# Multi-stage block: expert-routed LoRA projection, memory read, state-space convolution, masked feed-forward

A Trainium2 kernel in raw Bass, and a series of changes to it. Each change is traced through the code, then its result is given.

The kernel works on 2048 tokens in four groups of 512, held in `OUT`, and then runs a feed-forward part in seven chunks of the inner dimension. SP streams weights through four staging buffers; ACT writes the fp16 high half of most operands and the vector engine most of the low halves, and the PE combines them with three matmuls per product, as in `mm3`. The pool engine prepares the state-space parameters one counted step at a time. Results gather in the eight banks of `PS`, from which ACT and the vector engine read them out. Named semaphores with counted waits order every hand-over between engines.

## The inputs

The reference program's inputs, by name, type and shape:

~~~text
x: float32 [32, 64, 1024]
itok_B_0_7: int32 [32]
itok_B_78_3631: int32 [32]
L0_cond_W: float32 [1024, 1024]
L0_cond_Wr: float32 [8, 1024]
L0_cond_A: float32 [8, 16, 1024]
L0_cond_B: float32 [8, 1024, 16]
L0_ffn_Wq: float32 [64, 1024]
L0_ffn_Wr: float32 [48, 64]
L0_ffn_aux_keys: float32 [256, 64]
L0_ffn_aux_values: float32 [256, 1024]
L0_ffn_Wvd: float32 [64, 1024]
L0_ffn_Wvu: float32 [1024, 64]
L0_ffn_Wu1: float32 [256, 1024]
L0_ffn_bu1: float32 [256]
L0_ffn_Wu2: float32 [1, 256]
L0_ffn_bu2: float32 [1]
L0_ffn_gate_w1: float32 []
L0_ffn_gate_bias: float32 []
L0_ffn_log_rel: float32 [256]
L1_cond_log_dt: float32 [64]
L1_cond_C: float32 [64, 64, 2]
L1_cond_log_A_real: float32 [64, 64]
L1_cond_A_imag: float32 [64, 64]
L1_cond_D: float32 [64]
L1_ffn_c1_w: float32 [16, 1024]
L1_ffn_c2_w: float32 [3584, 16]
L1_ffn_w1: float32 [3584, 1024]
L1_ffn_w2t: float32 [3584, 1024]
~~~

## The kernel

This version passes the check below. Parts that the changes do not touch are left out, as marked.

~~~python
from contextlib import ExitStack
import numpy as np
import concourse.bass as bass
from concourse import mybir
F32 = mybir.dt.float32
F16 = mybir.dt.float16
I32 = mybir.dt.int32
ALU = mybir.AluOpType
ACT = mybir.ActivationFunctionType
AX_X = mybir.AxisListType.X
P = 128
B, H, L = 32, 64, 1024
TOK = B * H
KT = L // P
GT = 512
NG = TOK // GT
TPG = GT // P
BPT = P // H
HPG = H // NG
NE, RK = 8, 16
BOT, RD, NS = 64, 48, 256
UH = 256
SN = 64
TA, TB = 32, 32
RANK, INTER, BLK = 16, 3584, 64
IT = INTER // P
CI = 4
NC = IT // CI
RING = 6
BODY = 3
PAIR = 2 * P
STEP = 2
NT = TOK // P
SPC = NT // STEP
ST = STEP * P
OP = KT // 2
KROWS = L + P
RB = 32
C1R = 80
S_W = 64.0
S_R = 16.0
TWO_PI = 6.283185
LN2_HI, LN2_LO = 0.693359375, -2.12194440e-4
MAGIC = 12582912.0
BIG = 1.0e30
C_TB, C_TA, C_POS, C_EXP, C_PHA, C_PHB, C_SGN, C_ONE, C_E64, C_ID = 0, 32, 64, 72, 80, 81, 82, 83, 84, 85
C_N = C_ID + P
K_REL = C_N
K_SCAL = K_REL + NS
K_BU1, K_WU2 = K_SCAL + 3, K_SCAL + 5
K_MODE = K_WU2 + 2
K_N = K_MODE + 5 * H
# ... lines 53 to 67 left out
    def __init__(self, region, words):
        self.region, self.words, self.at = region, words, 0
# ... lines 70 to 84 left out
def build(nc, xT, WT, WrT, AT, BT, WqT, Wr, Wr2T, keysT, valuesT, WvdT, WvuT, Wu1T, packed, Dh, c1P, c2T, w1L, w2, ids,
          lens, out):
    with ExitStack() as ctx:
        def sem(name):
            return ctx.enter_context(nc.semaphore(name))
        OUT = ctx.enter_context(nc.sbuf_tensor("OUT", [P, KT, TOK], F32))
        XF = ctx.enter_context(nc.sbuf_tensor("XF", [P, KT * TOK], F32))
        WORDS = 20440
        AR = ctx.enter_context(nc.sbuf_tensor("AR", [P, WORDS], F32))
        PS = ctx.enter_context(nc.psum_tensor("PS", [P, 8, 512], F32))
        PSH = PS[:, :, :].bitcast(F16)
        kp = [nc.dram_tensor(n, (H, KROWS), F16).ap() for n in ("taps_hi", "taps_lo")]
# ... lines 97 to 130 left out
        MK = a.take([2 * NS])
        AV = a.take([2, 2 * BOT])
        SA = a.take([2 * NS])
# ... lines 134 to 231 left out
        s_str = sem("token_sums_read")
        s_rexp = sem("state_exp_small")
        s_dsm = sem("state_reciprocal")
        s_ph = sem("state_phases_ready")
# ... lines 236 to 241 left out
        s_dve = sem("vector_step")
        s_pool = sem("pool_step")
        s_one = sem("query_ones_set")
        s_wvu = sem("Wvu_loaded")
# ... lines 246 to 296 left out
        START = 4
# ... lines 298 to 311 left out
        NPC = len(pieces)
        N_A = 2
        XP = KT // 2
        BANK0 = [2, 3, 5, 6, 7, 2, 3, 2]
        WIDE = 5
        X1_BANK = [4, 6, 7]
        DVE_LO = (0, 3, 6)
        assert KT - 1 not in DVE_LO
        def h_bank(o, is_first):
            return BANK0[o] if is_first else 2 + o % 2
        def staged(n, shape):
            s = stage[n % 4][:, 0:int(np.prod(shape))]
            return s.rearrange("p (a b) -> p a b", a=shape[0]) if len(shape) == 2 else s
        def head_of(x, h, n):
            v = x.rearrange("p k (b h) -> p k h b", h=H)
            return v[:, :, bass.ds(h, n), :] if n > 1 else v[:, :, bass.ds(h, 1), :].rearrange("p k c b -> p k (c b)")
        def tok(g):
            return bass.ds(g * GT, GT)
        idv = ids.rearrange("(t c) -> c t", c=BPT)
        small_loads = [(cst, packed), (Dall[TA - 1:TA, :], Dh)]
        small_loads += [(ids_i[H * i:H * i + H, :], idv[i].partition_broadcast(H)) for i in range(BPT)]
        vT = OUT[:, :, (NG - 1) * GT:(NG - 1) * GT + NS]
        spare = OUT[:, :, NG * GT - NS:NG * GT]
        fold_keys, fold_rk = spare[0:BOT, 0, :], spare[0:RD, 1, :]
        fold_wr, fold_wr2 = spare[0:RD, 2, 0:BOT], spare[0:BOT, 3, 0:RD]
        vdT = [spare[:, 4 + k // 4, BOT * (k % 4):BOT * (k % 4) + BOT] for k in range(KT)]
        small_loads += [(len0_i, lens.partition_broadcast(P))]
        NSM = len(small_loads)
# ... lines 340 to 342 left out
        NSF = len(small_loads)
        w1v = w1L.rearrange("t p c -> (t p) c")
        def w1_source(pair, q):
            return w1v[bass.ds(pair * P, P), q * 512:q * 512 + 512]
        def w2_source(it, half):
            return w2[bass.ds(it * P, P), half * 512:half * 512 + 512]
        def as4(x):
            return x.rearrange("p (k i) -> p k i", k=4)
        N_C1, N_W1, N_C2, N_W2 = 2, 2 + 2 * CI, 2 + 2 * CI + 8, 2 + 2 * CI + 8 + 6
        CPC = INTER // 8
# ... lines 353 to 355 left out
            def w1_pair(which):
                slot = W1_SLOTS[(phase + 1) % BODY][which]
                return [(1, w1_source((s + 1) * (CI // 2) + which, q), slot * KT * PAIR + q * 512) for q in range(4)]
            def w2_half(c, tile, half):
                slot = (CI * (phase + c) + tile) % RING
                return (2, w2_source((s + c) * CI + tile, half), slot * L + half * 512)
# ... lines 362 to 368 left out
        def first(n):
            return isinstance(n, int) and n == 0
        w2_first = [(0, 0), (0, 1), (1, 0), (1, 1), (2, 0), (3, 0)]
        PPC = 16
        AT_STEP = [((0, 1), (), (), ()), ((), (), (2,), (3,)), ((), (), (4,), (5,)), ((), (), (6,), (7,)),
                   ((), (), (8,), (9,)), ((), (), (), ()), ((), (10,), (11,), (12, 13)), ((), (), (), (14, 15))]
        def w1_flat(part):
            return w1r[part].rearrange("p a b c -> p (a b c)")
        def ring_slot(part, ring, at):
            flat = w1_flat(part) if ring == 1 else w2r[part].rearrange("p a b -> p (a b)")
            return flat[:, at:at + 512]
        POOL_DEN, POOL_HALF = 31, 34
        PREV = 5
        KST_FIRST, KST_GROUP = 32, 32 * HPG
        def tap_rows(i, g, hh):
            src = kp[i][bass.ds(g * HPG + hh, 1), 0:L]
            return bass.AP(tensor=src.tensor, offset=src.offset, ap=[[TB, TA], [1, TB]])
        block = ctx.enter_context(nc.Block())
        @block.sync
        def _(sp):
            xv = xT.rearrange("(k p) t -> p k t", p=P)
            ov = out.rearrange("(k p) t -> p k t", p=P)
            for n, (hi, lo, src, shape, _) in enumerate(pieces):
                if n == N_A:
                    for k in range(0, KT, 2):
                        sp.dma_start(OUT[:, k:k + 2, 0:GT], xv[:, k:k + 2, 0:GT]).then_inc(s_xp[k // 2], 16)
                if n >= 4:
                    sp.wait_ge(s_shi, n - 3)
                    sp.wait_ge(s_slo, n - 3)
                sp.dma_start(staged(n, shape), src).then_inc(s_stage[n % 4], 16)
                if n == N_A + 3:
                    for dst, fold_src in small_loads[NSM:]:
                        sp.dma_start(dst, fold_src, allow_slow_non_contiguous=True).then_inc(s_fold, 16)
# ... lines 402 to 406 left out
            with sp.Fori(0, NG - 1) as g:
                sp.wait_ge(s_xh, XP + g)
                sp.dma_start(OUT[:, :, tok(g + 1)], xv[:, :, tok(g + 1)]).then_inc(s_x, 16)
                sp.wait_ge(s_kc, START + 2 * g + 2)
                for i in range(2):
# ... lines 412 to 425 left out
            def toeplitz(h, i):
                for j in range(2):
                    src = kp[j][bass.ds(h, 1), 0:L]
                    src = bass.AP(tensor=src.tensor, offset=src.offset, ap=[[1, P], [1, L]])
                    sp.dma_start(toep[i][j], src).then_inc(s_tp[i], 16)
            def piece(n, par, dst, src, first=False):
                if not first:
                    sp.wait_ge(s_fhi, n - 1)
                    sp.wait_ge(s_flo, n - 1)
                sp.dma_start(dst, src).then_inc(s_fst[par], 16)
# ... lines 436 to 440 left out
            def heads(q, pieces_of):
                for i in range(8):
                    if i in (0, 4):
                        pieces_of(q, i // 4)
                    sp.wait_ge(s_cv, 8 * q + i + 1)
                    toeplitz(8 * q + 4 + i, i % 4)
            def w1_piece(q, par):
                src = w1L[0:1, 0:P, 0:512]
                at = (q // 2) * (P * KT * PAIR) + (2 * (q % 2) + par) * 512
                src = bass.AP(tensor=src.tensor, offset=src.offset + at, ap=[[KT * PAIR, P], [1, 512]])
                piece(N_C1 + 2 * q + par, par, fst[par], src)
            def c2_piece(q, par):
                piece(N_W1 + 2 * (q - 4) + par, par, fst[par][0:C1R, 0:CPC],
                      c2T[:, bass.ds((2 * (q - 4) + par) * CPC, CPC)])
# ... lines 455 to 465 left out
            def chunk(s, phase, last=False):
                for j, (_, src, _) in enumerate(chunk_pieces(s, phase, last)):
                    piece(N_W2 + PPC * s + j, j % 2, fst[j % 2], src)
# ... lines 469 to 473 left out
            for j in range(SPC):
                w = 4 if j < SPC - 1 else 2
                for o in range(0, KT, w):
                    sp.wait_ge(s_oa, START + OP * (SPC * (NC - 1) + j) + (o + w) // 2)
                    sp.dma_start(ov[:, o:o + w, j * ST:j * ST + ST], OUT[:, o:o + w, j * ST:j * ST + ST]).then_inc(s_out, 16)
                    stores += 1
            sp.wait_ge(s_out, 16 * stores)
        @block.tensor
        def _(pe):
            def mm3(dst, lhs, rhs, k, n, more=False):
                (lh, ll), (rh, rl) = lhs, rhs
                pe.matmul(dst, lh, rh, start=(k == 0), stop=False)
                pe.matmul(dst, lh, rl, start=False, stop=False)
                return pe.matmul(dst, ll, rh, start=False, stop=(k == n - 1 and not more))
            tiles = []
            def fold():
                pe.wait_ge(s_fold, 16 * (NSF - NSM))
                pe.matmul(PS[0:RD, 4, 0:NS], fold_wr2, fold_keys, start=True, stop=True).then_inc(s_pre, 1)
                for n in range(2):
                    for k in range(KT):
                        mm = pe.matmul(PS[:, 4, NS + BOT * n:NS + BOT * n + BOT], vT[:, k, n * P:n * P + P], vdT[k],
                                       start=(k == 0), stop=(k == KT - 1))
                mm.then_inc(s_pre, 1)
            def fold_router():
                pe.wait_ge(s_gTs, 1)
                pe.matmul(PS[0:BOT, 4, 0:NS], fold_wr, fold_rk, start=True, stop=True).then_inc(s_pre, 1)
# ... lines 500 to 514 left out
            def group(g, is_first=False):
                def x_split(k):
                    if is_first and k % 2 == 0:
                        pe.wait_ge(s_xh, k // 2 + 1)
                        pe.wait_ge(s_xl, k // 2 + 1)
                def base(o, ks=range(KT)):
                    for k in ks:
                        mm3(PS[:, h_bank(o, is_first), :], [w[:, k, o * P:o * P + P] for w in Wsp],
                            [x[:, k, :] for x in xsp], k, KT, more=True)
                def lora(o):
                    dst = PS[:, h_bank(o, is_first), :]
                    (bh, bl), (gh, gl_) = [w[:, o * P:o * P + P] for w in Bsp], hgsp
                    pe.matmul(dst, bh, gh, start=False, stop=False)
                    pe.matmul(dst, bh, gl_, start=False, stop=False)
                    pe.matmul(dst, bl, gh, start=False, stop=True).then_inc(s_base, 1)
                def logits():
                    for t in range(TPG):
                        for k in range(KT):
                            mm = mm3(PS[:, 0, NE * t:NE * t + NE], [x[:, k, t * P:t * P + P] for x in xsp],
                                     [w[:, k, :] for w in Rsp], k, KT)
                    mm.then_inc(s_lg, 1)
                def down(ks=range(KT)):
                    for k in ks:
                        mm = mm3(PS[:, 1, :], [w[:, k, :] for w in Asp], [x[:, k, :] for x in xsp], k, KT)
                    if k == KT - 1:
                        mm.then_inc(s_ha, 1)
                def turn_gates():
                    pe.wait_ge(s_gx, g + 1)
                    for t in range(TPG):
                        mm = pe.transpose(PS[:, 4, t * P:t * P + P], Gx[:, t * P:t * P + P], ident)
                    mm.then_inc(s_gT, 1)
                if is_first:
                    pe.wait_ge(s_shi, N_A)
                    pe.wait_ge(s_slo, N_A)
                    for k in range(KT):
                        x_split(k)
                        down([k])
                    logits()
                    pe.wait_ge(s_nk, 1)
                    tiles.extend(nc.values_load_multi_w_load_instructions(
                        nk_i[0:1, :], engines=(mybir.EngineType.PE,), min_val=2, max_val=KT)[1])
                    for k in range(KT):
                        pe.wait_ge(s_shi, N_A + k + 1)
                        pe.wait_ge(s_slo, N_A + k + 1)
                        for o in range(WIDE):
                            base(o, [k])
                        if k == 5:
                            fold()
                    pe.wait_ge(s_shi, NPC)
                    pe.wait_ge(s_slo, NPC)
                    pe.wait_ge(s_prev, 4)
                    turn_gates()
                    pe.wait_ge(s_hgh, g + 1)
                    pe.wait_ge(s_hgl, g + 1)
                    for o in range(WIDE):
                        lora(o)
                    fold_router()
                    for o in range(WIDE, KT):
                        pe.wait_ge(s_hev, START + max(i for i in range(o) if BANK0[i] == BANK0[o]) + 1)
                        base(o)
                        lora(o)
                else:
                    pe.wait_ge(s_xh, XP + g)
                    pe.wait_ge(s_xl, XP + g)
                    logits()
                    pe.wait_ge(s_scr, START + TPG * g)
                    down()
                    for o in range(KT):
                        pe.wait_ge(s_hev, START + KT * g + o - 1)
                        base(o)
                        if o == 0:
                            turn_gates()
                            continue
                        if o == 1:
# ... lines 589 to 610 left out
                def scores(t):
                    pe.wait_ge(s_scr, START + TPG * g + t - 1)
                    pe.matmul(PS[:, 1 + 3 * (t % 2), :], qT[0:BOT, t * P:t * P + P], MK[0:BOT, :],
                              start=True, stop=True).then_inc(s_sc, 1)
# ... lines 615 to 678 left out
            def rank_product(g):
                pe.wait_ge(s_a1l, START + g - 1)
                for k in range(KT):
                    mm = mm3(PS[0:C1R, 6 + g % 2, :], [w[:, k, :] for w in c1s], [y[:, k, g * GT:g * GT + GT] for y in fsp], k, KT)
                mm.then_inc(s_a1, 1)
            rank_product(0)
            rank_product(1)
            def inter(n, s, j, t):
                if not first(n):
                    pe.wait_ge(s_mk, STEP * n + t - 1)
                T = STEP * j + t
                pe.matmul(PS[:, t, :], a1s[:, T * P:T * P + P], c2s[:, bass.ds(s * CI * P, CI * P)],
                          start=True, stop=True).then_inc(s_in, 1)
            def hidden(n, phase, j, t):
# ... lines 693 to 696 left out
                def operands(k):
                    if isinstance(k, int):
                        y = [x[:, k, T * P:T * P + P] for x in fsp]
                        return y, [w[:, a_:b_ + 1:b_ - a_, k, :] for w in w1r]
                    y = [x[:, bass.ds(k, 1), T * P:T * P + P].rearrange("p a b -> p (a b)") for x in fsp]
                    return y, [w[:, a_:b_ + 1:b_ - a_, bass.ds(k, 1), :].rearrange("p s a b -> p s (a b)") for w in w1r]
                (yh, yl), (wh, wl) = operands(0)
                pe.matmul(dst, yh, wh, start=True, stop=False)
                pe.matmul(dst, yh, wl, start=False, stop=False)
                with pe.Fori(1, tiles[T]) as k:
                    (kh, kl), (vh, vl) = operands(k)
                    pe.matmul(dst, kh, vh, start=False, stop=False)
# ... lines 709 to 761 left out
                                pe.wait_ge(s_fhi, N_W2 + PPC * s + 14)
                                pe.wait_ge(s_flo, N_W2 + PPC * s + 14)
                            hidden(n + 1, nphase, nj, o)
                        if more and o in (4, 5):
                            turn(n + 1, o - 4)
            with pe.Fori(0, NC - BODY, BODY) as s:
                for j in range(BODY):
                    chunk(s + j, j)
            chunk(NC - 1, (NC - 1) % BODY, last=True)
        @block.scalar
        def _(act):
            act.wait_ge(s_pz, 2)
            for dst, src in small_loads[:NSM]:
                act.dma_start(dst, src, allow_slow_non_contiguous=True).then_inc(s_small, 16)
            def hi_piece(n):
                hi, _, _, shape, scale = pieces[n]
                act.wait_ge(s_stage[n % 4], 16 * (n // 4 + 1))
                act.activation(hi, staged(n, shape), ACT.Copy, scale=scale).then_inc(s_shi, 1)
            def folded():
                act.wait_ge(s_pre, 2)
                act.activation(fold_rk, PS[0:RD, 4, 0:NS], ACT.Copy).then_inc(s_prev, 1)
                act.activation(MK[0:BOT, NS:2 * NS], fold_keys, ACT.Copy, scale=BOT ** -0.5).then_inc(s_prev, 1)
                for i in range(2):
                    act.activation(AV[:, :, BOT * i:BOT * i + BOT], PS[:, 4, NS:NS + 2 * BOT].rearrange("p (n c) -> p n c", n=2),
                                   ACT.Copy).then_inc(s_prev, 1)
            hi_piece(0)
            hi_piece(1)
            for n in range(N_A, NPC):
                if n == N_A:
                    for k in range(0, KT, 2):
                        act.wait_ge(s_xp[k // 2], 16)
                        act.activation(xsp[0][:, k:k + 2, :], OUT[:, k:k + 2, 0:GT], ACT.Copy).then_inc(s_xh, 1)
                hi_piece(n)
                if n == N_A + KT - 2:
                    act.wait_ge(s_pool, POOL_HALF)
                    act.activation(t_[1], t_[1], ACT.Sin, scale=TWO_PI).then_inc(s_rexp, 1)
                    act.activation(t_[2], t_[2], ACT.Sin, scale=TWO_PI / 2).then_inc(s_rexp, 1)
            folded()
            def turned_memory(g, half):
                act.wait_ge(s_eT, 2 * g + half + 1)
                act.activation(eT[:, :, half * 2 * P:half * 2 * P + 2 * P].rearrange("p n (t c) -> p n t c", t=2),
                               PS[:, 6, :].rearrange("p (t n c) -> p n t c", t=2, n=2), ACT.Copy).then_inc(s_eTs, 1)
            def reading(g):
                act.wait_ge(s_z, g + 1)
                act.activation(z_all[:, bass.ds(g * GT, GT)], PS[:, 7, :], ACT.Copy).then_inc(s_zc, 1)
            def group(g, is_first=False, last=False):
                act.wait_ge(s_d, g + 1)
                act.activation(gs[:, 3, :], gs[:, 2, :], ACT.Exp).then_inc(s_ex, 1)
                act.wait_ge(s_gT, g + 1)
                act.activation(gTs, PS[:, 4, :], ACT.Copy).then_inc(s_gTs, 1)
                act.wait_ge(s_hg, g + 1)
                act.activation(hgsp[0], hg32, ACT.Copy).then_inc(s_hgh, 1)
                for o in range(KT):
                    act.wait_ge(s_base, KT * g + o + 1)
                    act.wait_ge(s_oadd, START + KT * g + o - 1)
                    act.wait_ge(s_sq, START + 2 * (KT * g + o - 1))
                    act.activation(h32[:, o % 2, :], PS[:, h_bank(o, is_first), :], ACT.Copy, scale=1.0 / S_W).then_inc(s_hev, 1)
                    act.wait_ge(s_hev, START + KT * g + o + 1)
                    act.activation(hsp[0][:, o, :], h32[:, o % 2, :], ACT.Copy).then_inc(s_hh, 1)
                    if not is_first and o in (2, 3):
                        turned_memory(g - 1, o - 2)
                    if not is_first and o == 5:
                        reading(g - 1)
                    if is_first and o == 4:
                        act.wait_ge(s_pre, 3)
                        act.activation(MK[0:BOT, 0:NS], PS[0:BOT, 4, 0:NS], ACT.Copy, scale=RD ** -0.5).then_inc(s_prev, 1)
                    if o == (KT - 1 if is_first else 4):
                        act.wait_ge(s_ph, g + 1)
                        for i in range(3):
                            act.activation(ph[i], ph[i], ACT.Sin, scale=TWO_PI).then_inc(s_phd, 1)
                        for i in range(2):
                            act.activation(mg[i], mg[i], ACT.Exp).then_inc(s_phd, 1)
                if not last:
                    act.wait_ge(s_x, 16 * g + 16)
                    act.activation(xsp[0], OUT[:, :, tok(g + 1)], ACT.Copy).then_inc(s_xh, 1)
                act.wait_ge(s_q, g + 1)
                act.activation(qT[0:BOT + 1, :], PS[0:BOT + 1, 5, :], ACT.Copy).then_inc(s_qT, 1)
# ... lines 839 to 857 left out
            act.wait_ge(s_wvu, 32)
            act.activation(wvu[0], wvu32, ACT.Copy, scale=S_W).then_inc(s_wh, 1)
            act.wait_ge(s_un, 1)
            act.activation(gate[:, 7, :], gate[:, 6, :], ACT.Sigmoid, bias=scal[:, 2:3], scale=scal[:, 1:2]).then_inc(s_sg, 1)
            def high_memory(g):
                act.wait_ge(s_zg, g + 1)
                act.activation(zsp[:, bass.ds(g, 1), :].rearrange("p a t -> p (a t)"), z_all[:, bass.ds(g * GT, GT)],
                               ACT.Copy).then_inc(s_zh, 1)
            high_memory(0)
            for g in range(NG):
                for o in range(KT):
                    act.wait_ge(s_x1, START + KT * g + o + 1)
                    act.activation(fsp[0][:, o, tok(g)], OUT[:, o, tok(g)], ACT.Copy).then_inc(s_uh, 1)
                    if g + 1 < NG and o == 1:
                        high_memory(g + 1)
            act.wait_ge(s_lenl, 48)
            act.activation(idF, id32, ACT.Copy).then_inc(s_idf, 1)
            act.activation(len_f, len_i, ACT.Copy).then_inc(s_lenf, 1)
            def piece(n, par, dst, src, scale):
                act.wait_ge(s_fst[par], 8 * (n - par) + 16)
                act.activation(dst, src, ACT.Copy, scale=scale).then_inc(s_fhi, 1)
            for n in range(N_C1):
                piece(n, n, c1s[0][:, 4 * n:4 * n + 4, :], fst[n][:, 0:4 * C1R].rearrange("p (k c) -> p k c", k=4), S_W)
            def w1_piece(q, par):
                piece(N_C1 + 2 * q + par, par, w1_flat(0)[:, bass.ds((2 * q + par) * 512, 512)], fst[par], S_W)
            def c2_piece(q, par):
                piece(N_W1 + 2 * (q - 4) + par, par, c2s[:, bass.ds((2 * (q - 4) + par) * CPC, CPC)],
                      fst[par][0:C1R, 0:CPC], S_R)
            def convolved(q, pieces_of):
                for pair in range(4):
                    act.wait_ge(s_y, START + 4 * q + pair + 1)
                    act.activation(head_of(fsp[0], q * 8 + pair * 2, 2), y32[:, pair % 2, :].rearrange("p (k c b) -> p k c b", k=KT, c=2),
                                   ACT.Copy).then_inc(s_yh, 1)
                    if pair % 2:
                        pieces_of(q, pair // 2)
# ... lines 893 to 896 left out
            def first_w2(j):
                tile, half = w2_first[j]
                piece(N_C2 + j, j % 2, ring_slot(0, 2, tile * L + half * 512), fst[j % 2], S_W)
            def high_rank(g):
                act.wait_ge(s_a1, g + 1)
                act.activation(a1s[:, g * GT:g * GT + GT], PS[0:C1R, 6 + g % 2, :], ACT.Copy, scale=1.0 / S_W).then_inc(s_a1h, 1)
            def high(n, t):
                act.wait_ge(s_m, STEP * n + t + 1)
                if not first(n):
                    act.wait_ge(s_mT, STEP * n + t - 1)
                act.activation(mtok[t][:, 0, :], m32, ACT.Copy, scale=1.0 / S_W).then_inc(s_mh, 1)
            def turned(n, t, buf):
                act.wait_ge(s_mT, STEP * n + t + 1)
                if not first(n):
                    act.wait_ge(s_o, START + OP * (n - 1))
                act.activation(msp[buf][:, :, :, t * P:t * P + P],
                               PSH[:, 4 + t, :].rearrange("p (a i c) -> p a i c", a=2, i=CI), ACT.Copy).then_inc(s_mTs, 1)
# ... lines 914 to 928 left out
            def chunk(s, phase, last=False):
                what = chunk_pieces(s, phase, last)
                def pieces_of(js):
                    for j in js:
# ... lines 933 to 936 left out
                        elif j == 2:
                            act.wait_ge(s_g1, NT * s + 1)
                        elif j == 10:
                            act.wait_ge(s_g1, NT * s + NT)
                        elif j == 14:
                            act.wait_ge(s_o, START + OP * (SPC * s + SPC - 1) + OP // 2)
                        ring, _, at = what[j]
                        piece(N_W2 + PPC * s + j, j % 2, ring_slot(0, ring, at), fst[j % 2], S_W)
                for j in range(SPC):
                    n = SPC * s + j
                    start, behind_high, behind_first, behind_second = AT_STEP[j]
                    pieces_of(start)
                    if last and j == SPC - 1:
                        continue
                    high(n + 1, 0)
                    high(n + 1, 1)
                    pieces_of(behind_high)
                    turned(n + 1, 0, (j + 1) % 2)
                    pieces_of(behind_first)
                    turned(n + 1, 1, (j + 1) % 2)
                    pieces_of(behind_second)
            with act.Fori(0, NC - BODY, BODY) as s:
                for j in range(BODY):
                    chunk(s + j, j)
            chunk(NC - 1, (NC - 1) % BODY, last=True)
        @block.vector
        def _(dve):
            done = [0]
            def step(ins):
                ins.then_inc(s_dve, 1)
                done[0] += 1
                dve.wait_ge(s_dve, done[0])
            dve.memset(zpad, 0.0).then_inc(s_pz, 1)
            dve.memset(Dall, 0.0).then_inc(s_pz, 1)
            def lo_piece(n):
                hi, lo, _, shape, scale = pieces[n]
                dve.wait_ge(s_shi, n + 1)
                dve.scalar_tensor_tensor(out=lo, in0=staged(n, shape), scalar=scale, in1=hi, op0=ALU.mult,
                                         op1=ALU.subtract).then_inc(s_slo, 1)
            dve.memset(Qsp[0][:, :, BOT:BOT + 1], 1.0).then_inc(s_dve, 1)
            dve.memset(Qsp[1][:, :, BOT:BOT + 1], 0.0).then_inc(s_one, 1)
            done[0] = 1
            for n in range(N_A):
                lo_piece(n)
            for k in range(0, KT, 2):
                dve.wait_ge(s_xh, k // 2 + 1)
                dve.tensor_tensor(xsp[1][:, k:k + 2, :], OUT[:, k:k + 2, 0:GT], xsp[0][:, k:k + 2, :], ALU.subtract)\
                   .then_inc(s_xl, 1)
            dve.wait_ge(s_small, 16 * NSM)
            step(dve.tensor_copy(ids_f, ids_i))
            step(dve.tensor_copy(len0_f, len0_i))
            step(dve.tensor_reduce(nkf[:, 0, :], len0_f.rearrange("p (t c) -> p t c", c=BPT), AX_X, ALU.max))
            step(dve.tensor_scalar(nkf[:, 1, :], nkf[:, 0, :], 1.0 / P, (P - 1.0) / P - 0.5 + 0.5 / P, ALU.mult, ALU.add))
            step(dve.tensor_scalar(nkf[:, 1, :], nkf[:, 1, :], 2.0, float(KT), ALU.max, ALU.min))
            step(dve.tensor_scalar(nkf[:, 0, :], nkf[:, 1, :], MAGIC, -MAGIC, ALU.add, ALU.add))
            dve.tensor_copy(nk_i, nkf[:, 0, :]).then_inc(s_nk, 1)
            step(dve.tensor_tensor(b5, cst[:, C_EXP:C_EXP + NE].unsqueeze(1).broadcast_to([P, TOK // P, NE]),
                                   ids_f.unsqueeze(2).broadcast_to([P, TOK // P, NE]), ALU.is_equal))
            step(dve.tensor_scalar(b5, b5, 5.0, None, ALU.mult))
            for n in range(N_A, N_A + KT):
                lo_piece(n)
            dve.wait_ge(s_pool, POOL_DEN)
            dve.reciprocal(t_[0], t_[0]).then_inc(s_dsm, 1)
            for n in range(N_A + KT, NPC):
                lo_piece(n)
            def t8(i):
                return gts[:, i, :].rearrange("p (t e) -> p t e", t=TPG)
            def wide(ap, n):
                return ap.unsqueeze(2).broadcast_to([P, TPG, n])
            def row(ap):
                return ap.unsqueeze(1).broadcast_to([P, TPG, NE])
            iota = cst[:, C_EXP:C_EXP + NE]
            def split_taps(g):
                dve.wait_ge(s_k, g + 1)
                dve.wait_ge(s_kst, KST_FIRST + g * KST_GROUP)
                step(dve.tensor_scalar(kf, PS[0:TA, 5, :].rearrange("p (h b) -> p h b", h=HPG), 2.0 * S_W, None, ALU.mult))
                step(dve.scalar_tensor_tensor(out=kf[:, :, TB - 1], in0=Dall[:, bass.ds(g * HPG, HPG)], scalar=S_W,
                                              in1=kf[:, :, TB - 1], op0=ALU.mult, op1=ALU.add))
                dve.tensor_copy(ksp[0], kf).then_inc(s_kc, 1)
                dve.wait_ge(s_kc, START + 2 * g + 1)
                dve.tensor_tensor(ksp[1], kf, ksp[0], ALU.subtract).then_inc(s_kc, 1)
            def token_sums(g):
                dve.wait_ge(s_st, g + 1)
                dve.tensor_copy(st[:, :, bass.ds(TPG * g, TPG)], PS[:, 6, 0:3 * TPG].rearrange("p (a t) -> p a t", a=3))\
                   .then_inc(s_str, 1)
            def variances():
                dve.wait_ge(s_str, START + NG)
                dve.wait_ge(s_sq, START + 2 * KT * NG)
                dve.wait_ge(s_kst, KST_FIRST)
                step(dve.memset(ones, 1.0))
                step(dve.tensor_scalar(gate[:, 0, :], st[:, 0, :], 1.0 / L, None, ALU.mult))
                step(dve.tensor_tensor(gate[:, 1, :], gate[:, 0, :], gate[:, 0, :], ALU.mult))
                dve.scalar_tensor_tensor(out=gate[:, 1, :], in0=st[:, 1, :], scalar=1.0 / L, in1=gate[:, 1, :], op0=ALU.mult,
                                         op1=ALU.subtract).then_inc(s_var, 1)
            def group(g, last=False):
                dve.wait_ge(s_lg, g + 1)
# ... lines 1033 to 1035 left out
                for i in range(2):
# ... lines 1037 to 1043 left out
                    if i == 0:
                        step(dve.scalar_tensor_tensor(out=t8(5), in0=one, scalar=-BIG, in1=Lg, op0=ALU.mult, op1=ALU.add))
                        Lg = t8(5)
                dve.tensor_tensor(gs[:, 2, :], gs[:, 1, :], gs[:, 0, :], ALU.subtract).then_inc(s_d, 1)
                dve.wait_ge(s_ex, g + 1)
                step(dve.tensor_scalar(gs[:, 4, :], gs[:, 3, :], 1.0, None, ALU.add))
# ... lines 1050 to 1061 left out
                dve.wait_ge(s_hg, g + 1)
                dve.tensor_tensor(hgsp[1], hg32, hgsp[0], ALU.subtract).then_inc(s_hgl, 1)
                for o in range(KT):
                    dve.wait_ge(s_hh, KT * g + o + 1)
                    dve.tensor_tensor(hsp[1][:, o, :], h32[:, o % 2, :], hsp[0][:, o, :], ALU.subtract).then_inc(s_hl, 1)
                    dve.tensor_tensor(OUT[:, o, tok(g)], OUT[:, o, tok(g)], h32[:, o % 2, :], ALU.add).then_inc(s_oadd, 1)
                if not last:
                    dve.wait_ge(s_xh, XP + g + 1)
                    dve.tensor_tensor(xsp[1], OUT[:, :, tok(g + 1)], xsp[0], ALU.subtract).then_inc(s_xl, 1)
                for t in range(TPG):
                    dve.wait_ge(s_sc, TPG * g + t + 1)
# ... lines 1073 to 1111 left out
            dve.scalar_tensor_tensor(out=wvu[1][0:BOT, :], in0=wvu32[0:BOT, :], scalar=S_W, in1=wvu[0][0:BOT, :], op0=ALU.mult,
                                     op1=ALU.subtract).then_inc(s_wl, 1)
            def gated_memory(g):
                dve.wait_ge(s_gb, g + 1)
                dve.wait_ge(s_zc, g + 1)
                z = z_all[:, g * GT:g * GT + GT]
                dve.tensor_tensor(z, z, PS[:, g, :], ALU.mult).then_inc(s_zg, 1)
            def low_memory(g):
                z = z_all[:, g * GT:g * GT + GT]
                dve.wait_ge(s_zh, g + 1)
                dve.wait_ge(s_zg, g + 1)
                dve.tensor_tensor(zsp[BOT:2 * BOT, g, :], z[BOT:2 * BOT, :], zsp[BOT:2 * BOT, g, :], ALU.subtract).then_inc(s_zl, 1)
            gated_memory(0)
            low_memory(0)
            for g in range(NG):
                for o in range(KT):
                    dve.wait_ge(s_aux, KT * g + o + 1)
                    dve.scalar_tensor_tensor(out=OUT[:, o, tok(g)], in0=PS[:, X1_BANK[(KT * g + o) % 3], :], scalar=1.0 / S_W, in1=OUT[:, o, tok(g)],
                                             op0=ALU.mult, op1=ALU.add).then_inc(s_x1, 1)
                    if g + 1 < NG and o == 1:
# ... lines 1132 to 1138 left out
                    if o - 1 in DVE_LO:
                        k = o - 1
                        dve.wait_ge(s_uh, KT * g + k + 1)
                        dve.tensor_tensor(fsp[1][:, k, tok(g)], OUT[:, k, tok(g)], fsp[0][:, k, tok(g)], ALU.subtract)\
                           .then_inc(s_ul, 1)
            dve.wait_ge(s_lenf, 1)
# ... lines 1145 to 1149 left out
            dve.wait_ge(s_ym, 1)
            def piece(n, lo, src, hi, scale):
                dve.wait_ge(s_fhi, n + 1)
                dve.scalar_tensor_tensor(out=lo, in0=src, scalar=scale, in1=hi, op0=ALU.mult, op1=ALU.subtract).then_inc(s_flo, 1)
            for n in range(N_C1):
                c = [x[:, 4 * n:4 * n + 4, :] for x in c1s]
                piece(n, c[1], fst[n][:, 0:4 * C1R].rearrange("p (k c) -> p k c", k=4), c[0], S_W)
            def w1_piece(q, par):
                c = [w1_flat(part)[:, bass.ds((2 * q + par) * 512, 512)] for part in range(2)]
                piece(N_C1 + 2 * q + par, c[1], fst[par], c[0], S_W)
            def c2_piece(q, par):
                c = c2s[RB:RB + RANK, bass.ds((2 * (q - 4) + par) * CPC, CPC)]
                piece(N_W1 + 2 * (q - 4) + par, c, fst[par][RB:RB + RANK, 0:CPC], c, S_R)
            def convolved(q, pieces_of):
                def mask(pair):
                    dve.wait_ge(s_cv, 8 * q + 2 * pair + 2)
                    dve.wait_ge(s_yh, START + 4 * q + pair - 1)
                    dve.wait_ge(s_yl, START + 4 * q + pair - 1)
                    dve.tensor_tensor(y32[:, pair % 2, :], PS[:, pair, :], ymask.rearrange("p k c -> p (k c)"), ALU.mult)\
                       .then_inc(s_y, 1)
                def low(pair):
                    dve.wait_ge(s_yh, START + 4 * q + pair + 1)
                    c = [head_of(x, q * 8 + pair * 2, 2) for x in fsp]
                    dve.tensor_tensor(c[1], y32[:, pair % 2, :].rearrange("p (k c b) -> p k c b", k=KT, c=2), c[0], ALU.subtract)\
                       .then_inc(s_yl, 1)
                    if pair % 2:
                        pieces_of(q, pair // 2)
# ... lines 1177 to 1188 left out
            def first_w2(j):
                tile, half = w2_first[j]
                hi, lo = [ring_slot(part, 2, tile * L + half * 512) for part in range(2)]
                piece(N_C2 + j, lo, fst[j % 2], hi, S_W)
            def low_rank(g):
                dve.wait_ge(s_a1h, g + 1)
                c = a1s[2 * RB:2 * RB + RANK, g * GT:g * GT + GT]
                dve.scalar_tensor_tensor(out=c, in0=PS[2 * RB:2 * RB + RANK, 6 + g % 2, :], scalar=1.0 / S_W, in1=c,
                                         op0=ALU.mult, op1=ALU.subtract).then_inc(s_a1l, 1)
            def mask(n, t):
                sc = PS[:, t, :].rearrange("p (k i) -> p k i", i=BLK)
# ... lines 1200 to 1208 left out
            def masked(n, t):
                dve.wait_ge(s_mk, STEP * n + t + 1)
                dve.wait_ge(s_g1, STEP * n + t + 1)
                if not first(n) or t:
                    dve.wait_ge(s_ml, STEP * n + t)
                dve.scalar_tensor_tensor(out=m32, in0=PS[:, 2 + t, :], scalar=0.0, in1=mk[:, t, :], op0=ALU.max,
                                         op1=ALU.mult).then_inc(s_m, 1)
            def low(n, t):
                dve.wait_ge(s_mh, STEP * n + t + 1)
                dve.scalar_tensor_tensor(out=mtok[t][:, 1, :], in0=m32, scalar=1.0 / S_W, in1=mtok[t][:, 0, :], op0=ALU.mult,
                                         op1=ALU.subtract).then_inc(s_ml, 1)
            first_w2(0)
            first_w2(1)
# ... lines 1222 to 1235 left out
            def chunk(s, phase, last=False):
                what = chunk_pieces(s, phase, last)
                def pieces_of(js):
                    for j in js:
                        if j < len(what):
                            ring, _, at = what[j]
                            hi, lo = [ring_slot(part, ring, at) for part in range(2)]
                            piece(N_W2 + PPC * s + j, lo, fst[j % 2], hi, S_W)
                for j in range(SPC):
# ... lines 1245 to 1247 left out
                    def add(a):
                        dve.wait_ge(s_o, START + OP * n + a + 1)
                        c = OUT[:, 2 * a:2 * a + 2, j * ST:j * ST + ST]
                        dve.scalar_tensor_tensor(out=c, in0=PS[:, 6 + a % 2, :].rearrange("p (o t) -> p o t", o=2),
                                                 scalar=1.0 / S_W, in1=c, op0=ALU.mult, op1=ALU.add).then_inc(s_oa, 1)
# ... lines 1253 to 1274 left out
        def _(pool):
            done = [0]
            def step(ins):
                ins.then_inc(s_pool, 1)
                done[0] += 1
                pool.wait_ge(s_pool, done[0])
            def tt(out_, a_, b_, op):
                step(pool.tensor_tensor(out_, a_, b_, op))
            def ts(out_, a_, x, y, o0, o1):
                step(pool.tensor_scalar(out_, a_, x, y, o0, o1))
            def fraction(out_, a_, tmp):
                ts(tmp, a_, MAGIC, -MAGIC, ALU.add, ALU.add)
                tt(out_, a_, tmp, ALU.subtract)
            for one in from_start:
                pool.sem_inc(one, START)
# ... lines 1290 to 1303 left out
            tt(exps, p2, e2, ALU.mult)
            are, den, sn, sh, em = are_s, t_[0], t_[1], t_[2], t_[3]
            tt(R_s, are, dt_s, ALU.mult)
            ts(R_s, R_s, -1.0, 0.0, ALU.mult, ALU.add)
            tt(th_s, aim_s, dt_s, ALU.mult)
            ts(th_s, th_s, 1.0 / (2.0 * np.pi), 0.0, ALU.mult, ALU.add)
            tt(t_[4], are, are, ALU.mult)
            tt(t_[5], aim_s, aim_s, ALU.mult)
            tt(den, t_[4], t_[5], ALU.add)
            assert done[0] == POOL_DEN
            fraction(sn, th_s, t_[4])
            ts(sh, sn, 1.0, 0.0, ALU.mult, ALU.add)
            assert done[0] == POOL_HALF
            ts(em, R_s, 1.0 / 9, 1.0, ALU.mult, ALU.add)
            for i in range(8, 1, -1):
                tt(em, em, R_s, ALU.mult)
                ts(em, em, 1.0 / i, 1.0, ALU.mult, ALU.add)
            tt(em, em, R_s, ALU.mult)
            pool.wait_ge(s_rexp, 2)
            c1m, er, ei, u, v = t_[4], t_[5], t_[6], t_[7], t_[8]
            tt(c1m, sh, sh, ALU.mult)
# ... lines 1325 to 1348 left out
                def head(x):
                    return x[:, hs].unsqueeze(2).broadcast_to([P, HPG, TB])
                def ramp(at):
                    return cst[:, at:at + TB].unsqueeze(1).broadcast_to([P, HPG, TB])
# ... lines 1353 to 1388 left out
def kernel(**inputs):
# ... lines 1390 to 1392 left out
    def turned(w):
        return w.reshape(-1, KT, P)[:, :, ::-1].reshape(-1, L)
# ... lines 1395 to 1400 left out
    def rows(x):
        return np.broadcast_to(np.asarray(x).reshape(1, -1), (P, np.asarray(x).size))
# ... lines 1403 to 1433 left out
    for name, a in arrays.items():
        a = np.ascontiguousarray(a)
        given[f"in_{name}"] = a
        args.append(nc.dram_tensor(f"in_{name}", a.shape, mybir.dt.from_np(a.dtype), kind="ExternalInput").ap())
    args.append(nc.dram_tensor("out_0", (L, TOK), F32, kind="ExternalOutput").ap())
# ... lines 1439 to 1442 left out
~~~

## The check

Each version is built for the chip and then run in the instruction-level simulator with its race detector on. The run must end, and the outputs must be finite and agree with the reference within bounds. A version can fail by a data race (a PSUM bank conflict among them), a semaphore race, a deadlock, NaN or inf, wrong values, a read of memory that it has not written, or a refusal by the build. The simulator fills memory that was never written with NaN and refuses most reads of bytes that still belong to an earlier tile.

## Change 1, to the kernel above

~~~diff
--- before.py
+++ after.py
@@ -551,8 +551,7 @@
                         down([k])
                     logits()
                     pe.wait_ge(s_nk, 1)
-                    tiles.extend(nc.values_load_multi_w_load_instructions(
-                        nk_i[0:1, :], engines=(mybir.EngineType.PE,), min_val=2, max_val=KT)[1])
+                    tiles.extend(pe.value_load(nk_i[0:1, t:t + 1], min_val=2, max_val=KT) for t in range(NT))
                     for k in range(KT):
                         pe.wait_ge(s_shi, N_A + k + 1)
                         pe.wait_ge(s_slo, N_A + k + 1)
@@ -792,11 +791,10 @@
                         act.wait_ge(s_xp[k // 2], 16)
                         act.activation(xsp[0][:, k:k + 2, :], OUT[:, k:k + 2, 0:GT], ACT.Copy).then_inc(s_xh, 1)
                 hi_piece(n)
-                if n == N_A + KT - 2:
-                    act.wait_ge(s_pool, POOL_HALF)
-                    act.activation(t_[1], t_[1], ACT.Sin, scale=TWO_PI).then_inc(s_rexp, 1)
-                    act.activation(t_[2], t_[2], ACT.Sin, scale=TWO_PI / 2).then_inc(s_rexp, 1)
             folded()
+            act.wait_ge(s_pool, POOL_HALF)
+            act.activation(t_[1], t_[1], ACT.Sin, scale=TWO_PI).then_inc(s_rexp, 1)
+            act.activation(t_[2], t_[2], ACT.Sin, scale=TWO_PI / 2).then_inc(s_rexp, 1)
             def turned_memory(g, half):
                 act.wait_ge(s_eT, 2 * g + half + 1)
                 act.activation(eT[:, :, half * 2 * P:half * 2 * P + 2 * P].rearrange("p n (t c) -> p n t c", t=2),
@@ -973,15 +971,16 @@
                 dve.wait_ge(s_shi, n + 1)
                 dve.scalar_tensor_tensor(out=lo, in0=staged(n, shape), scalar=scale, in1=hi, op0=ALU.mult,
                                          op1=ALU.subtract).then_inc(s_slo, 1)
+            for n in range(N_A + KT):
+                if n == N_A:
+                    for k in range(0, KT, 2):
+                        dve.wait_ge(s_xh, k // 2 + 1)
+                        dve.tensor_tensor(xsp[1][:, k:k + 2, :], OUT[:, k:k + 2, 0:GT], xsp[0][:, k:k + 2, :], ALU.subtract)\
+                           .then_inc(s_xl, 1)
+                lo_piece(n)
             dve.memset(Qsp[0][:, :, BOT:BOT + 1], 1.0).then_inc(s_dve, 1)
             dve.memset(Qsp[1][:, :, BOT:BOT + 1], 0.0).then_inc(s_one, 1)
             done[0] = 1
-            for n in range(N_A):
-                lo_piece(n)
-            for k in range(0, KT, 2):
-                dve.wait_ge(s_xh, k // 2 + 1)
-                dve.tensor_tensor(xsp[1][:, k:k + 2, :], OUT[:, k:k + 2, 0:GT], xsp[0][:, k:k + 2, :], ALU.subtract)\
-                   .then_inc(s_xl, 1)
             dve.wait_ge(s_small, 16 * NSM)
             step(dve.tensor_copy(ids_f, ids_i))
             step(dve.tensor_copy(len0_f, len0_i))
@@ -993,8 +992,6 @@
             step(dve.tensor_tensor(b5, cst[:, C_EXP:C_EXP + NE].unsqueeze(1).broadcast_to([P, TOK // P, NE]),
                                    ids_f.unsqueeze(2).broadcast_to([P, TOK // P, NE]), ALU.is_equal))
             step(dve.tensor_scalar(b5, b5, 5.0, None, ALU.mult))
-            for n in range(N_A, N_A + KT):
-                lo_piece(n)
             dve.wait_ge(s_pool, POOL_DEN)
             dve.reciprocal(t_[0], t_[0]).then_inc(s_dsm, 1)
             for n in range(N_A + KT, NPC):
~~~

The PE reads tile counts through separate `value_load` calls, ACT's two `Sin` activations move after `folded()`, and the vector engine runs `lo_piece` through `N_A + KT - 1` before its `Qsp` memsets and count steps. Two things are to be checked: whether those `lo_piece` calls need nothing the vector engine now issues later, and whether `folded()` gets `s_pre` at 2 without needing `s_rexp`.

`lo_piece(n)` waits only for `s_shi` at `n + 1`, and the four subtractions only for `s_xh` at 1 to 4. ACT raises both. Its own wait on `s_pz` is met by the memsets of `zpad` and `Dall`, which still come first, and `hi_piece(n)` then waits for `s_stage[n % 4]`. SP stages piece 9 once `s_shi` and `s_slo` are 6. So all ten low pieces complete before the `Qsp` memsets and count steps, and these then raise `s_nk`. Behind it the PE issues one `value_load` for each of `NT` = 16 entries.

`fold()` runs after `k == 5`. It needs `s_nk`, `s_shi` and `s_slo` at 8, and the `s_fold` loads that SP issues at piece 5; its two increments bring `s_pre` to 2. Low pieces from 10 on stand behind `POOL_DEN` = 31. The pool's wait on `s_rexp` comes after step 34, and the kernel above raises `s_rexp` only once 34 is counted, so 31 is reached without it. `folded()` therefore completes, and the `Sin` activations follow, still behind step 34 and ahead of the pool's next use of `sh`, which stands behind `pool.wait_ge(s_rexp, 2)`.

Verdict: it passes the check.

Result: the version passed the check.

## Change 2, to the kernel above

~~~diff
--- before.py
+++ after.py
@@ -976,12 +976,6 @@
             dve.memset(Qsp[0][:, :, BOT:BOT + 1], 1.0).then_inc(s_dve, 1)
             dve.memset(Qsp[1][:, :, BOT:BOT + 1], 0.0).then_inc(s_one, 1)
             done[0] = 1
-            for n in range(N_A):
-                lo_piece(n)
-            for k in range(0, KT, 2):
-                dve.wait_ge(s_xh, k // 2 + 1)
-                dve.tensor_tensor(xsp[1][:, k:k + 2, :], OUT[:, k:k + 2, 0:GT], xsp[0][:, k:k + 2, :], ALU.subtract)\
-                   .then_inc(s_xl, 1)
             dve.wait_ge(s_small, 16 * NSM)
             step(dve.tensor_copy(ids_f, ids_i))
             step(dve.tensor_copy(len0_f, len0_i))
~~~

The vector engine no longer runs `lo_piece` for the first `N_A` pieces, nor the subtractions that write `xsp[1]` for the first token group. Two things are to be checked: whether `s_slo` still reaches every count that `sp` and `pe` wait for, and whether `xsp[1]` is written and `s_xl` raised before the first group's `down` and `logits` on the PE.

The vector engine's first low piece is now `lo_piece(2)`, so `s_slo` stands at `n - 1` after `lo_piece(n)`. SP's wait for `n - 3` at piece `n` is met by `lo_piece(n - 2)`, whose input was staged earlier, so SP keeps moving. The PE's `pe.wait_ge(s_slo, N_A)` is met by pieces 2 and 3, although the low halves of pieces 0 and 1 are never made. Pieces 2 to `NPC - 1` give `NPC - 2` increments, so `pe.wait_ge(s_slo, NPC)` is out of reach too. That wait stands much further down the PE's stream.

Before `down([0])`, `x_split(0)` waits for `s_xl` at 1. The four deleted subtractions gave the first four increments. The vector engine's next one is in `group(0)`, behind `dve.wait_ge(s_lg, g + 1)`. `s_lg` is raised by `logits()`, which the PE issues after all eight `down([k])`.

So the PE waits with `s_xl` still at 0 and the vector engine with `s_lg` still at 0. `fold()` lies behind `logits()`, so ACT cannot pass `act.wait_ge(s_pre, 2)` in `folded()` either.

Verdict: it deadlocks.

Result: the version deadlocked.

~~~text
DeadlockException: Deadlock detected!
simulate(): machine quiescent with 37 timeline(s) still parked — deadlock:
  core 0 I-100: parked on SemWait { wait: SyncWait { sync_type: semaphore, id: 115, ant_name: Some("prep_product"), wait_mode: sem_ge_imm, wait_value: Some(3), wait_reg: None }, receive_overhead_ns: 0 }
  core 0 I-10765: parked on SemWait { wait: SyncWait { sync_type: semaphore, id: 115, ant_name: Some("prep_product"), wait_mode: sem_ge_imm, wait_value: Some(2), wait_reg: None }, receive_overhead_ns: 8 }
  core 0 I-10766: parked on DeviceAcquire { device: Engine { engine: Activation, component: WAIT_STAGE }, role: OTHER, parts: DeviceParts { mask: 65535, mode: 0 } }
  core 0 I-10767: parked on DeviceAcquire { device: Engine { engine: Activation, component: WAIT_STAGE }, role: OTHER, parts: DeviceParts { mask: 65535, mode: 0 } }
[cut]
~~~

## Change 3, to the kernel above

~~~diff
--- before.py
+++ after.py
@@ -792,11 +792,10 @@
                         act.wait_ge(s_xp[k // 2], 16)
                         act.activation(xsp[0][:, k:k + 2, :], OUT[:, k:k + 2, 0:GT], ACT.Copy).then_inc(s_xh, 1)
                 hi_piece(n)
-                if n == N_A + KT - 2:
-                    act.wait_ge(s_pool, POOL_HALF)
-                    act.activation(t_[1], t_[1], ACT.Sin, scale=TWO_PI).then_inc(s_rexp, 1)
-                    act.activation(t_[2], t_[2], ACT.Sin, scale=TWO_PI / 2).then_inc(s_rexp, 1)
             folded()
+            act.wait_ge(s_pool, POOL_HALF)
+            act.activation(t_[1], t_[1], ACT.Sin, scale=TWO_PI).then_inc(s_rexp, 1)
+            act.activation(t_[2], t_[2], ACT.Sin, scale=TWO_PI / 2).then_inc(s_rexp, 1)
             def turned_memory(g, half):
                 act.wait_ge(s_eT, 2 * g + half + 1)
                 act.activation(eT[:, :, half * 2 * P:half * 2 * P + 2 * P].rearrange("p n (t c) -> p n t c", t=2),
~~~

ACT's wait on `s_pool` and its two `Sin` activations on `t_[1]` and `t_[2]` move from inside the `hi_piece` loop to after `folded()`. Two things are to be checked: whether `s_pre` can reach 2 for `folded()` without any work that waits on `s_rexp`, and whether `t_[1]` and `t_[2]` keep the pool's values until the later `Sin` activations read them.

The first two `s_pre` increments come from `fold()`, which the PE issues after `k == 5`. Ahead of it stand waits for `s_xh` and `s_xl` at 4, `s_nk` at 1, `s_shi` and `s_slo` at 8, and the `s_fold` loads issued at piece 5. High and low pieces 0 to 7, the `xsp` activations and subtractions, the count steps and SP's loads supply these. ACT must also get through piece `NPC - 1`, and low pieces from 10 on follow the wait for `POOL_DEN` = 31. The kernel above raises `s_rexp` only after seeing `s_pool` at 34, so the pool reaches 31 and 34 without it. `s_pre` therefore reaches 2.

`t_[1]` is `sn`, written at step 33, and `t_[2]` is `sh`, written at step 34. `act.wait_ge(s_pool, POOL_HALF)` still places both `Sin` activations behind these writes. After step 34 the pool builds `em`, which is `t_[3]`, from `R_s`, and then stops at `pool.wait_ge(s_rexp, 2)`. The vector engine's `reciprocal` touches `t_[0]`. `tt(c1m, sh, sh, ALU.mult)` stands behind that stop, so it reads the finished sines.

Verdict: it passes the check.

Result: the version passed the check.
